# A change to a kernel

A Trainium2 kernel in raw Bass. Each change is traced through the code before it is run; then its result is given, and at the end why.

## The inputs

The reference program's inputs, by name, type and shape:

~~~text
dense_ctx: float32 [512, 16]
ids: int32 [512, 39]
tbl_0: float32 [125000, 16]
tbl_1: float32 [125000, 16]
tbl_2: float32 [1250, 16]
tbl_3: float32 [1250, 16]
tbl_4: float32 [12500, 16]
tbl_5: float32 [1000, 16]
tbl_6: float32 [1250, 16]
tbl_7: float32 [125000, 16]
tbl_8: float32 [1000, 16]
tbl_9: float32 [1000, 16]
tbl_10: float32 [1000, 16]
tbl_11: float32 [1250, 16]
tbl_12: float32 [1250, 16]
tbl_13: float32 [1250, 16]
tbl_14: float32 [1250, 16]
tbl_15: float32 [1250, 16]
tbl_16: float32 [12500, 16]
tbl_17: float32 [1000, 16]
tbl_18: float32 [12500, 16]
tbl_19: float32 [1000, 16]
tbl_20: float32 [1250, 16]
tbl_21: float32 [125000, 16]
tbl_22: float32 [125000, 16]
tbl_23: float32 [125000, 16]
tbl_24: float32 [1250, 16]
tbl_25: float32 [125000, 16]
tbl_26: float32 [125000, 16]
tbl_27: float32 [1000, 16]
tbl_28: float32 [125000, 16]
tbl_29: float32 [12500, 16]
tbl_30: float32 [12500, 16]
tbl_31: float32 [1000, 16]
tbl_32: float32 [1250, 16]
tbl_33: float32 [12500, 16]
tbl_34: float32 [12500, 16]
tbl_35: float32 [125000, 16]
tbl_36: float32 [1250, 16]
tbl_37: float32 [125000, 16]
tbl_38: float32 [1250, 16]
W_top1: float32 [400, 512]
b_top1: float32 [512]
W_top2: float32 [512, 256]
b_top2: float32 [256]
W_top3: float32 [256, 1]
L0_rec_W0: float32 [128, 1521]
L0_rec_b0: float32 [128]
L0_rec_W1: float32 [128, 4992]
L0_rec_b1: float32 [128]
L0_rec_W2: float32 [128, 4992]
L0_rec_b2: float32 [128]
~~~

## The kernel

This version passes the check below.

~~~python
from contextlib import ExitStack
import concourse.bass as bass
from concourse import mybir
F32 = mybir.dt.float32
F32R = mybir.dt.float32r
I32 = mybir.dt.int32
ALU = mybir.AluOpType
ACT = mybir.ActivationFunctionType
AX = mybir.AxisListType
P = 128
BATCH, FIELDS, DIM, HID = 512, 39, 16, 128
CTX = 16
TOP1, TOP2 = 512, 256
TILE_B = P // DIM
TILES = 4
GROUP_B = TILE_B * TILES
GROUP_N = P * TILES
GROUPS = BATCH // GROUP_B
NT = GROUPS * TILES
QUARTERS = P // GROUP_B
PER_Q = -(-FIELDS // QUARTERS)
SHORT_Q = FIELDS - PER_Q * (QUARTERS - 1)
COLS = QUARTERS * PER_Q
REPS, CHUNKS = 3, 7
ROWS = REPS * FIELDS
LAST_ROWS = 2 * FIELDS
HALF = (FIELDS - 1) // 2
BANK_F = 4
BANKS = -(-FIELDS // BANK_F)
LAST_F = FIELDS - BANK_F * (BANKS - 1)
RING = 5
GRAM = FIELDS + 1
ACT_SCALES = (1, 3, 5, 7, 9)
DVE_SCALES = (0, 2, 4, 6, 8)
POOL_SUMS = ((1, 3), (5,), (7,))
DVE_SUMS = ((0, 2), (4,), (6,), (8,))
N_ACT, N_DVE = len(ACT_SCALES), len(DVE_SCALES)
PRODUCTS = TILES * N_ACT
assert N_ACT == N_DVE
N_POOL_SUM, N_CHAIN, N_TAIL = len(POOL_SUMS), len(DVE_SUMS), 4
PAIR_SLOTS = ((1, 2), (1, 3), (1, 4), (2, 0), (2, 1), (2, 3), (2, 4))
LAYER0_SLOTS = ((1, 9), (2, 1), (2, 3), (2, 5), (2, 7), (3, 0), (3, 2))
EARLY = 4
def fields_of(m):
    return BANK_F if m < BANKS - 1 else LAST_F
def tower(nc, dense_ctx, ids, table, bases, W_top1, b_top1, W_top2, b_top2, W_top3,
          W0, b0, W1, b1, W2, b2, out):
    ctx = ExitStack()
    with ctx:
        def sb(name, shape, dt=F32):
            return ctx.enter_context(nc.sbuf_tensor(name, shape, dt))
        def pb(name):
            return ctx.enter_context(nc.psum_tensor(name, [P, 512], F32))
        def sem(name):
            return ctx.enter_context(nc.semaphore(name))
        ident = sb("ident", [P, P])
        mask = sb("mask", [P, TILE_B])
        ids_all = sb("ids_all", [P, GROUPS, PER_Q], I32)
        base = sb("base", [P, PER_Q], I32)
        idx = [sb(f"idx{u}", [P, PER_Q], I32) for u in range(2)]
        emb = [sb(f"emb{u}", [P, PER_Q, DIM]) for u in range(2)]
        embq = [sb(f"embq{u}", [P, DIM, PER_Q]) for u in range(2)]
        embt = [sb(f"embt{u}", [GROUP_B, DIM, COLS]) for u in range(2)]
        x0t = [sb(f"x0t{u}", [P, TILES, COLS]) for u in range(2)]
        x0t3 = sb("x0t3", [P, TILES, ROWS])
        x0r = sb("x0r", [ROWS, GROUP_N])
        late = sb("late", [P, CHUNKS * GROUP_N])
        x1h = [sb(f"x1h{u}", [P, GROUP_N], F32R) for u in range(2)]
        x1l = [sb(f"x1l{u}", [P, GROUP_N], F32R) for u in range(2)]
        w0t = sb("w0t", [ROWS, CHUNKS, HID])
        w1h = sb("w1h", [P, FIELDS * HID], F32R)
        w1l = sb("w1l", [P, FIELDS * HID], F32R)
        w2t = sb("w2t", [P, FIELDS, HID])
        prod = [sb(f"prod{m}", [P, BANK_F * HID]) for m in range(BANKS)]
        acc_d = [sb(f"acc_d{u}", [P, BANK_F * HID]) for u in range(2)]
        acc_p = [sb(f"acc_p{u}", [P, BANK_F * HID]) for u in range(2)]
        x2t = [sb(f"x2t{u}", [P, HID]) for u in range(2)]
        bdiag = [sb(f"bdiag{u}", [P, TILE_B, GRAM]) for u in range(2)]
        gram = sb("gram", [P, GRAM, BATCH])
        z0raw = sb("z0raw", [P, BATCH])
        b0c = sb("b0c", [P, 1])
        b2c = sb("b2c", [P, 1])
        b0s = sb("b0s", [P, 1])
        b2s = sb("b2s", [P, 1])
        wt3 = sb("wt3", [P, TOP2 // P])
        bt1 = sb("bt1", [P, TOP1 // P])
        bt2 = sb("bt2", [P, TOP2 // P])
        dctx = sb("dctx", [P, BATCH // P, CTX])
        yrow = x0r[0:1, :]
        flat = gram[:, :, :].rearrange("p c b -> p (c b)")
        w1raw = flat[:, 0:FIELDS * HID]
        w2raw = flat[:, 5120:5120 + FIELDS * HID]
        w0raw = flat[:, 10240:10240 + FIELDS * FIELDS]
        w0sym = flat[:, 12288:12288 + CHUNKS * ROWS]
        pairs = late[0:ROWS, :].rearrange("p (c n) -> p c n", c=CHUNKS)
        wt1 = late[:, 0:3 * TOP1].rearrange("p (c n) -> p c n", c=3)
        wt2 = late[:, 3 * TOP1:3 * TOP1 + TOP1 // P * TOP2].rearrange("p (c n) -> p c n", n=TOP2)
        wt1c = late[0:CTX, 5 * GROUP_N:6 * GROUP_N]
        dctxt = late[0:CTX, 6 * GROUP_N:7 * GROUP_N]
        z0s, z2s = prod[0], prod[1]
        h1 = [prod[2 + c] for c in range(TOP1 // P)]
        h2 = [prod[6 + c] for c in range(TOP2 // P)]
        x0d = nc.dram_tensor("x0_scratch", [2, 2 * FIELDS, GROUP_N], F32, kind="Internal").ap()
        yb = [pb(f"yb{i}") for i in range(RING)]
        p0 = pb("p0")
        pt = pb("pt")
        pg = pb("pg")
        ids_in = sem("ids_in")
        idx_ready = sem("idx_ready")
        gathered = [sem(f"gathered{u}") for u in range(2)]
        embq_ready = sem("embq_ready")
        embt_in = sem("embt_in")
        weights_in = sem("weights_in")
        w2_in = sem("w2_in")
        small_in = sem("small_in")
        b1_in = sem("b1_in")
        dense_in = sem("dense_in")
        consts = sem("consts")
        w0_sym = sem("w0_sym")
        w_turned = sem("w_turned")
        w_hi = sem("w_hi")
        w_lo = sem("w_lo")
        columns_free = sem("columns_free")
        x0t_in = sem("x0t_in")
        x0t3_ready = sem("x0t3_ready")
        x0_turned = sem("x0_turned")
        x0r_ready = sem("x0r_ready")
        x0d_out = sem("x0d_out")
        rolled_in = [sem(f"rolled_in{h}") for h in range(2)]
        pairs_ready = sem("pairs_ready")
        l0_done = sem("l0_done")
        x1h_ready = sem("x1h_ready")
        x1l_ready = sem("x1l_ready")
        z0_ready = sem("z0_ready")
        bank_ready = sem("bank_ready")
        act_scaled = sem("act_scaled")
        dve_scaled = sem("dve_scaled")
        pool_summed = sem("pool_summed")
        chain_summed = sem("chain_summed")
        tail_summed = sem("tail_summed")
        bdiag_ready = sem("bdiag_ready")
        gram_done = sem("gram_done")
        gram_copied = sem("gram_copied")
        z2_done = sem("z2_done")
        z_ready = sem("z_ready")
        ctx_turned = sem("ctx_turned")
        bias_ready = sem("bias_ready")
        h1_done = sem("h1_done")
        h1_ready = sem("h1_ready")
        h2_done = sem("h2_done")
        h2_ready = sem("h2_ready")
        y_done = sem("y_done")
        y_ready = sem("y_ready")
        y_out = sem("y_out")
        def wait_scaled(eng, T, m):
            if m in ACT_SCALES:
                eng.wait_ge(act_scaled, T * N_ACT + ACT_SCALES.index(m) + 1)
            else:
                eng.wait_ge(dve_scaled, T * N_DVE + DVE_SCALES.index(m) + 1)
        def wait_product_free(eng, T, m):
            for k, ms in enumerate(POOL_SUMS):
                if m in ms:
                    eng.wait_ge(pool_summed, T * N_POOL_SUM + k + 1)
            for k, ms in enumerate(DVE_SUMS):
                if m in ms:
                    eng.wait_ge(chain_summed, T * N_CHAIN + k + 1)
            if m == BANKS - 1:
                eng.wait_ge(tail_summed, T * N_TAIL + 1)
        def at_least(T, n):
            return not isinstance(T, int) or T >= n
        W_BANKS = -(-FIELDS // 4)
        W0_BANKS = -(-CHUNKS // 4)
        TURNS = W0_BANKS + 2 * W_BANKS
        block = ctx.enter_context(nc.Block())
        @block.sync
        def _(sp):
            sp.dma_start(base[:, :], bases).then_inc(ids_in, 16)
            for h in range(QUARTERS):
                n = PER_Q if h < QUARTERS - 1 else SHORT_Q
                sp.dma_start(ids_all[h * GROUP_B:(h + 1) * GROUP_B, :, 0:n],
                             ids[:, h * PER_Q:h * PER_Q + n].rearrange("(g b) i -> b g i", b=GROUP_B)).then_inc(ids_in, 16)
            sp.dma_start(w0raw, W0).then_inc(weights_in, 16)
            sp.dma_start(w1raw, W1).then_inc(weights_in, 16)
            sp.dma_start(w2raw, W2).then_inc(w2_in, 16)
            sp.dma_start(dctx[:, :, :], dense_ctx.rearrange("(c p) n -> p c n", p=P)).then_inc(small_in, 16)
            with nc.allow_non_contiguous_dma(reason="a few bias columns"):
                sp.dma_start(wt3[:, :], W_top3.rearrange("(c p) n -> p (c n)", p=P)).then_inc(small_in, 16)
                sp.dma_start(bt1[:, :], b_top1.rearrange("(c p) -> p c", p=P)).then_inc(small_in, 16)
                sp.dma_start(bt2[:, :], b_top2.rearrange("(c p) -> p c", p=P)).then_inc(small_in, 16)
            def samples(g, u):
                for h in range(QUARTERS):
                    sp.dma_start(embt[u][:, :, h * PER_Q:(h + 1) * PER_Q],
                                 embq[u][h * GROUP_B:(h + 1) * GROUP_B, :, :]).then_inc(embt_in, 16)
            def columns(g, u):
                for t in range(TILES):
                    sp.dma_start(x0t[u][:, t, :], embt[u][t * TILE_B:(t + 1) * TILE_B, :, :]).then_inc(x0t_in, 16)
            def rolled(g, u):
                sp.wait_ge(x0r_ready, g + 1)
                sp.dma_start(x0d[u, :, :], x0r[0:2 * FIELDS, :]).then_inc(x0d_out, 16)
                sp.wait_ge(x0d_out, (g + 1) * 16)
                for h, (c0, c1) in enumerate(((0, EARLY), (EARLY, CHUNKS))):
                    for q in range(REPS):
                        n = c1 - c0 - (1 if q == REPS - 1 and c1 == CHUNKS else 0)
                        first = x0d[u, c0 + CHUNKS * q:c0 + CHUNKS * q + FIELDS, :]
                        row = first.ap[0][0]
                        src = bass.AP(first.tensor, first.offset, [[row, FIELDS], [row, n], [1, GROUP_N]])
                        sp.dma_start(pairs[q * FIELDS:(q + 1) * FIELDS, c0:c0 + n, :], src).then_inc(rolled_in[h], 16)
            def period(g, u, more=2):
                if more > 0:
                    if at_least(g, 1):
                        sp.wait_ge(act_scaled, g * PRODUCTS)
                        sp.wait_ge(dve_scaled, g * PRODUCTS)
                        sp.wait_ge(bdiag_ready, g * PRODUCTS)
                        sp.sem_inc(columns_free, 1)
                    sp.wait_ge(embt_in, (g + 2) * (16 * QUARTERS))
                    columns(g + 1, 1 - u)
                    rolled(g + 1, 1 - u)
                if more > 1:
                    sp.wait_ge(embq_ready, g + 3)
                    samples(g + 2, u)
            sp.wait_ge(embq_ready, 1)
            samples(0, 0)
            sp.wait_ge(embt_in, 16 * QUARTERS)
            columns(0, 0)
            rolled(0, 0)
            sp.wait_ge(embq_ready, 2)
            samples(1, 1)
            period(0, 0)
            period(1, 1)
            with sp.Fori(1, GROUPS // 2 - 1) as it:
                period(it * 2, 0)
                period(it * 2 + 1, 1)
            period(GROUPS - 2, 0, 1)
            sp.wait_ge(l0_done, GROUPS)
            sp.dma_start(wt1, W_top1[0:3 * P, :].rearrange("(c p) n -> p c n", p=P)).then_inc(dense_in, 16)
            sp.dma_start(wt1c, W_top1[3 * P:3 * P + CTX, :]).then_inc(dense_in, 16)
            sp.dma_start(wt2, W_top2.rearrange("(c p) n -> p c n", p=P)).then_inc(dense_in, 16)
            sp.wait_ge(y_ready, 1)
            sp.dma_start(out.rearrange("b n -> n b"), yrow).then_inc(y_out, 16)
            sp.wait_ge(y_out, 16)
        @block.gpsimd
        def _(pool):
            def rows_of(g, u):
                pool.tensor_tensor(idx[u][:, 0:SHORT_Q], ids_all[:, g, 0:SHORT_Q] if isinstance(g, int) else
                                   ids_all[:, bass.ds(g, 1), 0:SHORT_Q].rearrange("p g i -> p (g i)"),
                                   base[:, 0:SHORT_Q], ALU.add).then_inc(idx_ready, 1)
                n = (QUARTERS - 1) * GROUP_B
                pool.tensor_tensor(idx[u][0:n, SHORT_Q:PER_Q], ids_all[0:n, g, SHORT_Q:PER_Q] if isinstance(g, int) else
                                   ids_all[0:n, bass.ds(g, 1), SHORT_Q:PER_Q].rearrange("p g i -> p (g i)"),
                                   base[0:n, SHORT_Q:PER_Q], ALU.add).then_inc(idx_ready, 1)
            def gather(u, i):
                n = P if i < SHORT_Q else (QUARTERS - 1) * GROUP_B
                pool.indirect_dma_start(emb[u][0:n, i, :], None, table[:, :],
                                        bass.IndirectOffsetOnAxis(idx[u][0:n, i:i + 1], 0)).then_inc(gathered[u], 16)
            for u in range(2):
                pool.memset(emb[u][:, :, :], 0.0).then_inc(consts, 1)
            pool.wait_ge(consts, 2)
            pool.wait_ge(ids_in, 16 * (1 + QUARTERS))
            for u in range(2):
                rows_of(u, u)
                pool.wait_ge(idx_ready, 2 * (u + 1))
                for i in range(PER_Q):
                    gather(u, i)
            pool.memset(ident[:, :], 1.0).then_inc(consts, 1)
            pool.memset(mask[:, :], 1.0).then_inc(consts, 1)
            pool.wait_ge(consts, 3)
            pool.affine_select(out=ident[:, :], in_=ident[:, :], compare_op=ALU.is_equal, fill=0.0,
                               base=0, pattern=[[-1, P]], channel_multiplier=1).then_inc(consts, 1)
            pool.wait_ge(consts, 5)
            pool.affine_select(out=mask[:, :], in_=mask[:, :], compare_op=ALU.is_ge, fill=0.0,
                               base=0, pattern=[[-DIM, TILE_B]], channel_multiplier=1).then_inc(consts, 1)
            pool.wait_ge(consts, 6)
            pool.affine_select(out=mask[:, :], in_=mask[:, :], compare_op=ALU.is_ge, fill=0.0,
                               base=DIM - 1, pattern=[[DIM, TILE_B]], channel_multiplier=-1).then_inc(consts, 1)
            pool.wait_ge(consts, 7)
            for u in range(2):
                pool.tensor_copy(bdiag[u][:, :, FIELDS], mask[:, :]).then_inc(consts, 1)
            def tile(g, t, u):
                T = g * TILES + t
                if at_least(T, 2):
                    pool.wait_ge(gram_done, T - 1)
                pool.tensor_tensor(bdiag[t % 2][:, :, 0:FIELDS],
                                   mask[:, :, None].to_broadcast([P, TILE_B, FIELDS]),
                                   x0t[u][:, t, None, 0:FIELDS].to_broadcast([P, TILE_B, FIELDS]),
                                   ALU.mult).then_inc(bdiag_ready, N_ACT)
            def sums(g, t, k):
                T = g * TILES + t
                acc = acc_p[t % 2]
                for m in POOL_SUMS[k]:
                    wait_scaled(pool, T, m)
                if k == 0:
                    if at_least(T, 2):
                        pool.wait_ge(tail_summed, (T - 2) * N_TAIL + 2)
                    a, b = (prod[m][:, :] for m in POOL_SUMS[0])
                    pool.tensor_tensor(acc[:, :], a, b, ALU.add).then_inc(pool_summed, 1)
                else:
                    pool.wait_ge(pool_summed, T * N_POOL_SUM + k)
                    pool.tensor_tensor(acc[:, :], acc[:, :], prod[POOL_SUMS[k][0]][:, :],
                                       ALU.add).then_inc(pool_summed, 1)
            def period(g, u, more):
                pool.wait_ge(x0t_in, (g + 1) * (16 * TILES))
                todo = list(range(PER_Q)) if more else []
                if more:
                    pool.wait_ge(embq_ready, g + 1)
                for t in range(TILES):
                    tile(g, t, u)
                    if more and t == 0:
                        rows_of(g + 2, u)
                    for s in range(N_POOL_SUM):
                        if more and t == 0 and s == 0:
                            pool.wait_ge(idx_ready, 2 * (g + 3))
                        sums(g, t, s)
                        if todo:
                            gather(u, todo.pop(0))
            period(0, 0, True)
            period(1, 1, True)
            with pool.Fori(1, GROUPS // 2 - 1) as it:
                period(it * 2, 0, True)
                period(it * 2 + 1, 1, True)
            period(GROUPS - 2, 0, False)
            period(GROUPS - 1, 1, False)
        @block.scalar
        def _(act):
            with nc.allow_non_contiguous_dma(reason="a few bias columns"):
                act.dma_start(b0c[:, :], b0.rearrange("(p n) -> p n", n=1)).then_inc(small_in, 16)
                act.dma_start(b2c[:, :], b2.rearrange("(p n) -> p n", n=1)).then_inc(small_in, 16)
            act.dma_start(prod[BANKS - 1][:, LAST_F * HID:BANK_F * HID],
                          b1.rearrange("(a h) -> a h", a=1).to_broadcast([P, HID])).then_inc(b1_in, 16)
            for n in range(W0_BANKS + W_BANKS):
                act.wait_ge(w_turned, n + 1)
                if n < W0_BANKS:
                    for i in range(4 * n, min(4 * n + 4, CHUNKS)):
                        rows = ROWS if i < CHUNKS - 1 else LAST_ROWS
                        op = act.activation(w0t[0:rows, i, :], yb[n % RING][0:rows, (i % 4) * HID:(i % 4 + 1) * HID], ACT.Copy)
                    op.then_inc(w_hi, 1)
                else:
                    j = 4 * (n - W0_BANKS)
                    w = min(4, FIELDS - j) * HID
                    act.activation(w1h[:, j * HID:j * HID + w], yb[n % RING][:, 0:w], ACT.Copy).then_inc(w_hi, 1)
            act.wait_ge(small_in, 16 * 6)
            act.activation(b0s[:, :], b0c[:, :], ACT.Copy, scale=float(DIM)).then_inc(bias_ready, 1)
            act.activation(b2s[:, :], b2c[:, :], ACT.Copy, scale=float(DIM)).then_inc(bias_ready, 1)
            def copy_fields(g):
                act.wait_ge(x0_turned, g + 1)
                if at_least(g, 1):
                    act.wait_ge(pairs_ready, g * CHUNKS)
                act.activation(x0r[:, :], pt[0:ROWS, :], ACT.Copy).then_inc(x0r_ready, 1)
            def dims_outside(g, half_g, u):
                act.wait_ge(gathered[u], (half_g + 1) * (16 * PER_Q))
                if at_least(g, 2):
                    act.wait_ge(embt_in, (g - 1) * (16 * QUARTERS))
                act.activation(embq[u][:, :, :], emb[u][:, :, :].rearrange("p i d -> p d i"),
                               ACT.Copy).then_inc(embq_ready, 1)
            def three_times(g, u):
                act.wait_ge(x0t_in, (g + 1) * (16 * TILES))
                if at_least(g, 1):
                    act.wait_ge(x0_turned, g)
                act.activation(x0t3[:, :, :].rearrange("p t (r j) -> p t r j", r=REPS),
                               x0t[u][:, :, None, 0:FIELDS].to_broadcast([P, TILES, REPS, FIELDS]),
                               ACT.Copy).then_inc(x0t3_ready, 1)
            def high_part(g, u):
                act.wait_ge(l0_done, g + 1)
                if at_least(g, 2):
                    act.wait_ge(bank_ready, (g - 1) * (TILES * BANKS))
                act.activation(x1h[u][:, :], p0[:, :], ACT.Identity, bias=b0c[:, :]).then_inc(x1h_ready, 1)
            def copy_gram(T):
                act.wait_ge(gram_done, T + 1)
                act.activation(gram[:, :, bass.ds(T * TILE_B, TILE_B)],
                               pg[:, 0:TILE_B * GRAM].rearrange("p (b c) -> p c b", c=GRAM),
                               ACT.Copy).then_inc(gram_copied, 1)
            def scale(g, t, u, m):
                T = g * TILES + t
                act.wait_ge(bank_ready, T * BANKS + m + 1)
                if at_least(T, 1):
                    wait_product_free(act, T - 1, m)
                for i in range(fields_of(m)):
                    j = BANK_F * m + i
                    op = act.activation(prod[m][:, i * HID:(i + 1) * HID], yb[m % RING][:, i * HID:(i + 1) * HID],
                                        ACT.Copy, scale=x0t[u][:, t, j:j + 1])
                op.then_inc(act_scaled, 1)
            def period(g, half_g, u, more):
                for t in range(TILES):
                    T = g * TILES + t
                    for n, m in enumerate(ACT_SCALES):
                        scale(g, t, u, m)
                        if more > 0 and (t, n) == (0, 2):
                            three_times(g + 1, 1 - u)
                        if more > 0 and (t, n) == (0, 4):
                            copy_fields(g + 1)
                        if more > 0 and (t, n) == (3, 1):
                            high_part(g + 1, 1 - u)
                        if more > 1 and (t, n) == (3, 4):
                            dims_outside(g + 2, half_g + 1, u)
                        if n == 1 and at_least(T, 2):
                            copy_gram(T - 2)
            dims_outside(0, 0, 0)
            dims_outside(1, 0, 1)
            three_times(0, 0)
            copy_fields(0)
            high_part(0, 0)
            period(0, 0, 0, 2)
            period(1, 0, 1, 2)
            with act.Fori(1, GROUPS // 2 - 1) as it:
                period(it * 2, it, 0, 2)
                period(it * 2 + 1, it, 1, 2)
            period(GROUPS - 2, GROUPS // 2 - 1, 0, 1)
            period(GROUPS - 1, GROUPS // 2 - 1, 1, 0)
            copy_gram(NT - 2)
            copy_gram(NT - 1)
            act.wait_ge(ctx_turned, 1)
            act.activation(dctxt, pt[0:CTX, :], ACT.Copy).then_inc(z_ready, 1)
            act.wait_ge(z0_ready, GROUPS)
            act.wait_ge(pool_summed, NT * N_POOL_SUM)
            act.wait_ge(tail_summed, NT * N_TAIL)
            act.activation(z0s[:, :], z0raw[:, :], ACT.Identity, bias=b0s[:, :]).then_inc(z_ready, 1)
            act.wait_ge(z2_done, 1)
            act.activation(z2s[:, :], p0[:, :], ACT.Identity, bias=b2s[:, :]).then_inc(z_ready, 1)
            for c in range(TOP1 // P):
                act.wait_ge(h1_done, c + 1)
                act.activation(h1[c][:, :], yb[c][:, :], ACT.Relu, bias=bt1[:, c:c + 1]).then_inc(h1_ready, 1)
            for c in range(TOP2 // P):
                act.wait_ge(h2_done, c + 1)
                act.activation(h2[c][:, :], (pt, pg)[c][:, :], ACT.Relu, bias=bt2[:, c:c + 1]).then_inc(h2_ready, 1)
            act.wait_ge(y_done, 1)
            act.activation(yrow, p0[0:1, :], ACT.Copy).then_inc(y_ready, 1)
        @block.vector
        def _(dve):
            dve.wait_ge(weights_in, 32)
            step = FIELDS + 1
            def cut(at, n):
                return w0raw[:, at:at + step * (n - 1) + 1:step]
            for s in range(HALF + 1):
                at = (s % CHUNKS) * ROWS + (s // CHUNKS) * FIELDS
                n = FIELDS - s
                if s == 0:
                    dve.tensor_copy(w0sym[:, at:at + FIELDS], cut(0, FIELDS)).then_inc(w0_sym, 1)
                else:
                    dve.tensor_tensor(w0sym[:, at:at + n], cut(s, n), cut(FIELDS * s, n), ALU.add).then_inc(w0_sym, 1)
                    dve.tensor_tensor(w0sym[:, at + n:at + FIELDS], cut(step * n + s - FIELDS, s),
                                      cut(step * n + FIELDS * (s - FIELDS), s), ALU.add).then_inc(w0_sym, 1)
            for n in range(W0_BANKS, TURNS):
                k = n - W0_BANKS
                j = 4 * (k % W_BANKS)
                w = min(4, FIELDS - j) * HID
                dve.wait_ge(w_turned, n + 1)
                if k < W_BANKS:
                    dve.wait_ge(w_hi, n + 1)
                    dve.tensor_tensor(w1l[:, j * HID:j * HID + w], yb[n % RING][:, 0:w],
                                      w1h[:, j * HID:j * HID + w].bitcast(F32), ALU.subtract).then_inc(w_lo, 1)
                else:
                    dve.tensor_copy(w2t[:, j:j + w // HID, :].rearrange("p j h -> p (j h)"),
                                    yb[n % RING][:, 0:w]).then_inc(w_lo, 1)
            def pair_chunk(g, c):
                rows = ROWS if c < CHUNKS - 1 else LAST_ROWS
                if c == 0:
                    dve.wait_ge(x0r_ready, g + 1)
                if c in (0, EARLY):
                    dve.wait_ge(rolled_in[c // EARLY], (g + 1) * (16 * REPS))
                dve.tensor_tensor(pairs[0:rows, c, :], pairs[0:rows, c, :], x0r[0:rows, :],
                                  ALU.mult).then_inc(pairs_ready, 1)
            def low_part(g, u):
                dve.wait_ge(x1h_ready, g + 1)
                dve.scalar_tensor_tensor(out=x1l[u][:, :], in0=p0[:, :], scalar=b0c[:, :],
                                         in1=x1h[u][:, :].bitcast(F32), op0=ALU.add,
                                         op1=ALU.subtract).then_inc(x1l_ready, 1)
            def sum_dims(g):
                dve.wait_ge(l0_done, g + 1)
                dve.tensor_reduce(z0raw[:, bass.ds(g * GROUP_B, GROUP_B)],
                                  p0[:, :].rearrange("p (b d) -> p b d", d=DIM), AX.X,
                                  ALU.add).then_inc(z0_ready, 1)
            def scale(g, t, u, m):
                T = g * TILES + t
                n = fields_of(m)
                dve.wait_ge(bank_ready, T * BANKS + m + 1)
                if at_least(T, 1):
                    wait_product_free(dve, T - 1, m)
                dve.tensor_tensor(prod[m][:, 0:n * HID].rearrange("p (j h) -> p j h", h=HID),
                                  yb[m % RING][:, 0:n * HID].rearrange("p (j h) -> p j h", h=HID),
                                  x0t[u][:, t, BANK_F * m:BANK_F * m + n, None].to_broadcast([P, n, HID]),
                                  ALU.mult).then_inc(dve_scaled, 1)
            def chain_sum(g, t, k):
                T = g * TILES + t
                acc = acc_d[t % 2]
                for m in DVE_SUMS[k]:
                    wait_scaled(dve, T, m)
                if k == 0:
                    if at_least(T, 2):
                        dve.wait_ge(tail_summed, (T - 1) * N_TAIL)
                    a, b = (prod[m][:, :] for m in DVE_SUMS[0])
                    dve.tensor_tensor(acc[:, :], a, b, ALU.add).then_inc(chain_summed, 1)
                else:
                    dve.wait_ge(chain_summed, T * N_CHAIN + k)
                    dve.tensor_tensor(acc[:, :], acc[:, :], prod[DVE_SUMS[k][0]][:, :],
                                      ALU.add).then_inc(chain_summed, 1)
            def tail_sum(T, p, k):
                acc = acc_d[p]
                if k == 0:
                    dve.wait_ge(chain_summed, (T + 1) * N_CHAIN)
                    wait_scaled(dve, T, BANKS - 1)
                    dve.tensor_tensor(acc[:, :], acc[:, :], prod[BANKS - 1][:, :], ALU.add).then_inc(tail_summed, 1)
                    return
                dve.wait_ge(tail_summed, T * N_TAIL + k)
                if k == 1:
                    dve.wait_ge(pool_summed, (T + 1) * N_POOL_SUM)
                    dve.tensor_tensor(acc[:, :], acc[:, :], acc_p[p][:, :], ALU.add).then_inc(tail_summed, 1)
                elif k == 2:
                    dve.tensor_tensor(acc[:, 0:2 * HID], acc[:, 0:2 * HID], acc[:, 2 * HID:4 * HID],
                                      ALU.add).then_inc(tail_summed, 1)
                else:
                    if at_least(T, 2):
                        dve.wait_ge(gram_done, T - 1)
                    dve.tensor_tensor(x2t[p][:, :], acc[:, 0:HID], acc[:, HID:2 * HID],
                                      ALU.add).then_inc(tail_summed, 1)
            def period(g, u, more):
                for t in range(TILES):
                    T = g * TILES + t
                    for n, m in enumerate(DVE_SCALES):
                        scale(g, t, u, m)
                        if n > 0:
                            chain_sum(g, t, n - 1)
                        if n < N_TAIL and at_least(T, 1):
                            tail_sum(T - 1, (t + 1) % 2, n)
                        if more:
                            if (t, n) in PAIR_SLOTS:
                                pair_chunk(g + 1, PAIR_SLOTS.index((t, n)))
                            if (t, n) == (3, 2):
                                low_part(g + 1, 1 - u)
                            if (t, n) == (3, 3):
                                sum_dims(g + 1)
            for c in range(CHUNKS):
                pair_chunk(0, c)
            low_part(0, 0)
            sum_dims(0)
            dve.wait_ge(b1_in, 16)
            period(0, 0, True)
            period(1, 1, True)
            with dve.Fori(1, GROUPS // 2 - 1) as it:
                period(it * 2, 0, True)
                period(it * 2 + 1, 1, True)
            period(GROUPS - 2, 0, True)
            period(GROUPS - 1, 1, False)
            for k in range(N_TAIL):
                tail_sum(NT - 1, (NT - 1) % 2, k)
        @block.tensor
        def _(pe):
            pe.wait_ge(consts, 9)
            pe.wait_ge(w0_sym, 2 * HALF + 1)
            def wait_bank(n):
                if n < W0_BANKS + RING:
                    if n >= RING:
                        pe.wait_ge(w_hi, n - RING + 1)
                else:
                    pe.wait_ge(w_lo, n - RING - W0_BANKS + 1)
            for n in range(TURNS):
                if n >= RING:
                    wait_bank(n)
                if n == W0_BANKS + W_BANKS:
                    pe.wait_ge(w2_in, 16)
                if n < W0_BANKS:
                    for i in range(4 * n, min(4 * n + 4, CHUNKS)):
                        rows = ROWS if i < CHUNKS - 1 else LAST_ROWS
                        op = pe.transpose(yb[n % RING][0:rows, (i % 4) * HID:(i % 4 + 1) * HID],
                                          w0sym[:, i * ROWS:i * ROWS + rows], ident[:, :])
                else:
                    raw = w1raw if n < W0_BANKS + W_BANKS else w2raw
                    j0 = 4 * ((n - W0_BANKS) % W_BANKS)
                    for j in range(j0, min(j0 + 4, FIELDS)):
                        op = pe.transpose(yb[n % RING][:, (j - j0) * HID:(j - j0 + 1) * HID],
                                          raw[:, j * HID:(j + 1) * HID], ident[:, :])
                op.then_inc(w_turned, 1)
            def turn_fields(g, u):
                pe.wait_ge(x0t3_ready, g + 1)
                if at_least(g, 1):
                    pe.wait_ge(x0r_ready, g)
                for t in range(TILES):
                    op = pe.transpose(pt[0:ROWS, t * P:(t + 1) * P], x0t3[:, t, :], ident[:, :])
                op.then_inc(x0_turned, 1)
            def layer0(g, c):
                if c == 0 and at_least(g, 1):
                    pe.wait_ge(x1h_ready, g)
                    pe.wait_ge(x1l_ready, g)
                    pe.wait_ge(z0_ready, g)
                rows = ROWS if c < CHUNKS - 1 else LAST_ROWS
                pe.wait_ge(pairs_ready, g * CHUNKS + c + 1)
                op = pe.matmul(p0[:, :], w0t[0:rows, c, :], pairs[0:rows, c, :],
                               start=(c == 0), stop=(c == CHUNKS - 1))
                if c == CHUNKS - 1:
                    op.then_inc(l0_done, 1)
            def gram_product(T, p):
                pe.wait_ge(tail_summed, (T + 1) * N_TAIL)
                pe.wait_ge(bdiag_ready, (T + 1) * N_ACT)
                if at_least(T, 1):
                    pe.wait_ge(gram_copied, T)
                pe.matmul(pg[:, 0:TILE_B * GRAM], x2t[p][:, :],
                          bdiag[p][:, :, :].rearrange("p b c -> p (b c)"),
                          start=True, stop=True).then_inc(gram_done, 1)
            def layer1_bank(g, t, u, m):
                T = g * TILES + t
                if m >= RING:
                    wait_scaled(pe, T, m - RING)
                elif at_least(T, 1):
                    wait_scaled(pe, T - 1, m + BANKS - RING)
                w = fields_of(m) * HID
                at = BANK_F * m * HID
                cols = slice(t * P, (t + 1) * P)
                hi, lo = x1h[u][:, cols], x1l[u][:, cols]
                pe.matmul(yb[m % RING][:, 0:w], hi, w1h[:, at:at + w], start=True, stop=False)
                pe.matmul(yb[m % RING][:, 0:w], hi, w1l[:, at:at + w], start=False, stop=False)
                pe.matmul(yb[m % RING][:, 0:w], lo, w1h[:, at:at + w], start=False,
                          stop=True).then_inc(bank_ready, 1)
            def period(g, u, more):
                pe.wait_ge(x1h_ready, g + 1)
                pe.wait_ge(x1l_ready, g + 1)
                for t in range(TILES):
                    T = g * TILES + t
                    for m in range(BANKS):
                        layer1_bank(g, t, u, m)
                        if m == 2 and at_least(T, 2):
                            gram_product(T - 2, t % 2)
                        if m == 8 and t == 0 and more:
                            turn_fields(g + 1, 1 - u)
                        if (t, m) in LAYER0_SLOTS and more:
                            layer0(g + 1, LAYER0_SLOTS.index((t, m)))
            turn_fields(0, 0)
            pe.wait_ge(w_hi, W0_BANKS)
            for c in range(CHUNKS):
                layer0(0, c)
            pe.wait_ge(w_hi, W0_BANKS + W_BANKS)
            pe.wait_ge(w_lo, 2 * W_BANKS)
            period(0, 0, True)
            period(1, 1, True)
            with pe.Fori(1, GROUPS // 2 - 1) as it:
                period(it * 2, 0, True)
                period(it * 2 + 1, 1, True)
            period(GROUPS - 2, 0, True)
            period(GROUPS - 1, 1, False)
            pe.wait_ge(small_in, 16 * 6)
            pe.wait_ge(x0r_ready, GROUPS)
            for c in range(BATCH // P):
                op = pe.transpose(pt[0:CTX, c * P:(c + 1) * P], dctx[:, c, :], ident[:, :])
            op.then_inc(ctx_turned, 1)
            gram_product(NT - 2, 0)
            gram_product(NT - 1, 1)
            pe.wait_ge(gram_copied, NT)
            for j in range(FIELDS):
                op = pe.matmul(p0[:, :], w2t[:, j, :], gram[:, j, :], start=(j == 0), stop=(j == FIELDS - 1))
            op.then_inc(z2_done, 1)
            pe.wait_ge(z_ready, 2)
            pe.wait_ge(dense_in, 16 * 3)
            for c in range(TOP1 // P):
                wait_scaled(pe, NT - 1, BANKS - RING + c)
                cols = slice(c * P, (c + 1) * P)
                pe.matmul(yb[c][:, :], wt1[:, 0, cols], z0s[:, :], start=True, stop=False)
                pe.matmul(yb[c][:, :], wt1[:, 1, cols], gram[:, FIELDS, :], start=False, stop=False)
                pe.matmul(yb[c][:, :], wt1c[:, cols], dctxt, start=False, stop=False)
            pe.wait_ge(z_ready, 3)
            for c in range(TOP1 // P):
                pe.matmul(yb[c][:, :], wt1[:, 2, c * P:(c + 1) * P], z2s[:, :], start=False,
                          stop=True).then_inc(h1_done, 1)
            for c in range(TOP1 // P):
                pe.wait_ge(h1_ready, c + 1)
                for o in range(TOP2 // P):
                    op = pe.matmul((pt, pg)[o][:, :], wt2[:, c, o * P:(o + 1) * P], h1[c][:, :],
                                   start=(c == 0), stop=(c == TOP1 // P - 1))
                    if c == TOP1 // P - 1:
                        op.then_inc(h2_done, 1)
            for c in range(TOP2 // P):
                pe.wait_ge(h2_ready, c + 1)
                op = pe.matmul(p0[0:1, :], wt3[:, c:c + 1], h2[c][:, :], start=(c == 0), stop=(c == TOP2 // P - 1))
            op.then_inc(y_done, 1)
_REST = ["W_top1", "b_top1", "W_top2", "b_top2", "W_top3", "L0_rec_W0", "L0_rec_b0",
         "L0_rec_W1", "L0_rec_b1", "L0_rec_W2", "L0_rec_b2"]
def kernel(**inputs):
    import numpy as _np
    import concourse.bacc as _bacc
    from concourse import mybir as _mybir
    from concourse.bass_utils import run_bass_kernel_spmd as _run
    nc = _bacc.Bacc("TRN2", target_bir_lowering=False, num_devices=1,
                     dynamic_dma_scratch_size=8192)
    arrays, aps = {}, {}
    tables = [_np.asarray(inputs[f"tbl_{j}"]) for j in range(FIELDS)]
    begins = [0]
    for t in tables[:-1]:
        begins.append(begins[-1] + t.shape[0])
    begins += [0] * (COLS - FIELDS)
    laid = {"table": _np.concatenate(tables, axis=0),
            "bases": _np.repeat(_np.array(begins, _np.int32).reshape(QUARTERS, PER_Q), GROUP_B, axis=0)}
    for name in ["dense_ctx", "ids", "table", "bases"] + _REST:
        a = _np.ascontiguousarray(laid[name] if name in laid else inputs[name])
        arrays[f"in_{name}_dram"] = a
        aps[name] = nc.dram_tensor(f"in_{name}_dram", a.shape, _mybir.dt.from_np(a.dtype),
                                   kind="ExternalInput").ap()
    out = nc.dram_tensor("out_0_dram", (BATCH, 1), _mybir.dt.float32, kind="ExternalOutput").ap()
    tower(nc, aps["dense_ctx"], aps["ids"], aps["table"], aps["bases"], *[aps[n] for n in _REST], out)
    r = _run(nc, [arrays], core_ids=[0])
    return r.results[0]["out_0_dram"]
~~~

## The check

Each version is built for the chip and then run in the instruction-level simulator with its race detector on. The run must end, and the outputs must be finite and agree with the reference within bounds. A version can fail by a data race, a semaphore race, a deadlock, NaN or inf, wrong values, a read of memory that it has not written, or a refusal by the build. The simulator fills memory that was never written with NaN and refuses most reads of bytes that still belong to an earlier tile.

## Change 1, to the kernel above

~~~diff
--- before.py
+++ after.py
@@ -30,16 +30,21 @@
 LAST_F = FIELDS - BANK_F * (BANKS - 1)
 RING = 5
 GRAM = FIELDS + 1
-ACT_SCALES = (1, 3, 5, 7, 9)
-DVE_SCALES = (0, 2, 4, 6, 8)
-POOL_SUMS = ((1, 3), (5,), (7,))
-DVE_SUMS = ((0, 2), (4,), (6,), (8,))
+ACT_SCALES = (1, 2, 4, 6, 7, 9)
+DVE_SCALES = (0, 3, 5, 8)
+POOL_SUMS = ((1, 2), (4,), (6,))
+DVE_SUMS = ((0, 3), (5,), (7,), (8,))
 N_ACT, N_DVE = len(ACT_SCALES), len(DVE_SCALES)
-PRODUCTS = TILES * N_ACT
-assert N_ACT == N_DVE
 N_POOL_SUM, N_CHAIN, N_TAIL = len(POOL_SUMS), len(DVE_SUMS), 4
-PAIR_SLOTS = ((1, 2), (1, 3), (1, 4), (2, 0), (2, 1), (2, 3), (2, 4))
-LAYER0_SLOTS = ((1, 9), (2, 1), (2, 3), (2, 5), (2, 7), (3, 0), (3, 2))
+CHAIN_AT = {4: 0, 6: 1, 8: 2}
+LAST_CHAIN_AT = 0
+TAIL_AT = {1: 0, 3: 1, 5: 2, 7: 3}
+GRAM_AT = 2
+PAIR_SLOTS = ((0, 6), (0, 8), (1, 2), (1, 6), (2, 0), (2, 4), (2, 8))
+LAYER0_SLOTS = ((1, 1), (1, 4), (1, 7), (2, 1), (2, 5), (2, 8), (3, 3))
+HIGH_SLOT, LOW_SLOT, Z0_SLOT = (3, 4), (3, 5), (3, 8)
+DIMS_SLOT, THREE_SLOT, TURN_SLOT, COPY_SLOT = (2, 1), (3, 1), (3, 5), (3, 7)
+GATHERS_AT_ONCE = 2
 EARLY = 4
 def fields_of(m):
     return BANK_F if m < BANKS - 1 else LAST_F
@@ -62,6 +67,7 @@
         embq = [sb(f"embq{u}", [P, DIM, PER_Q]) for u in range(2)]
         embt = [sb(f"embt{u}", [GROUP_B, DIM, COLS]) for u in range(2)]
         x0t = [sb(f"x0t{u}", [P, TILES, COLS]) for u in range(2)]
+        x0a = sb("x0a", [P, TILES, COLS])
         x0t3 = sb("x0t3", [P, TILES, ROWS])
         x0r = sb("x0r", [ROWS, GROUP_N])
         late = sb("late", [P, CHUNKS * GROUP_N])
@@ -120,8 +126,9 @@
         w_turned = sem("w_turned")
         w_hi = sem("w_hi")
         w_lo = sem("w_lo")
-        columns_free = sem("columns_free")
-        x0t_in = sem("x0t_in")
+        sp_waited = sem("sp_waited")
+        x0a_in = sem("x0a_in")
+        x0t_in = [sem(f"x0t_in{u}") for u in range(2)]
         x0t3_ready = sem("x0t3_ready")
         x0_turned = sem("x0_turned")
         x0r_ready = sem("x0r_ready")
@@ -191,9 +198,9 @@
                 for h in range(QUARTERS):
                     sp.dma_start(embt[u][:, :, h * PER_Q:(h + 1) * PER_Q],
                                  embq[u][h * GROUP_B:(h + 1) * GROUP_B, :, :]).then_inc(embt_in, 16)
-            def columns(g, u):
+            def columns(dst, g, u, done):
                 for t in range(TILES):
-                    sp.dma_start(x0t[u][:, t, :], embt[u][t * TILE_B:(t + 1) * TILE_B, :, :]).then_inc(x0t_in, 16)
+                    sp.dma_start(dst[:, t, :], embt[u][t * TILE_B:(t + 1) * TILE_B, :, :]).then_inc(done, 16)
             def rolled(g, u):
                 sp.wait_ge(x0r_ready, g + 1)
                 sp.dma_start(x0d[u, :, :], x0r[0:2 * FIELDS, :]).then_inc(x0d_out, 16)
@@ -205,26 +212,28 @@
                         row = first.ap[0][0]
                         src = bass.AP(first.tensor, first.offset, [[row, FIELDS], [row, n], [1, GROUP_N]])
                         sp.dma_start(pairs[q * FIELDS:(q + 1) * FIELDS, c0:c0 + n, :], src).then_inc(rolled_in[h], 16)
+            def prepare(g, u):
+                sp.wait_ge(embq_ready, g + 1)
+                samples(g, u)
+                if at_least(g, 1):
+                    sp.wait_ge(x0t3_ready, g)
+                    sp.sem_inc(sp_waited, 1)
+                sp.wait_ge(embt_in, (g + 1) * (16 * QUARTERS))
+                columns(x0a, g, u, x0a_in)
+                rolled(g, u)
             def period(g, u, more=2):
                 if more > 0:
                     if at_least(g, 1):
-                        sp.wait_ge(act_scaled, g * PRODUCTS)
-                        sp.wait_ge(dve_scaled, g * PRODUCTS)
-                        sp.wait_ge(bdiag_ready, g * PRODUCTS)
-                        sp.sem_inc(columns_free, 1)
-                    sp.wait_ge(embt_in, (g + 2) * (16 * QUARTERS))
-                    columns(g + 1, 1 - u)
-                    rolled(g + 1, 1 - u)
+                        sp.wait_ge(act_scaled, g * (TILES * N_ACT))
+                        sp.sem_inc(sp_waited, 1)
+                        sp.wait_ge(dve_scaled, g * (TILES * N_DVE))
+                        sp.wait_ge(bdiag_ready, g * (TILES * N_DVE))
+                    columns(x0t[1 - u], g + 1, 1 - u, x0t_in[1 - u])
                 if more > 1:
-                    sp.wait_ge(embq_ready, g + 3)
-                    samples(g + 2, u)
-            sp.wait_ge(embq_ready, 1)
-            samples(0, 0)
-            sp.wait_ge(embt_in, 16 * QUARTERS)
-            columns(0, 0)
-            rolled(0, 0)
-            sp.wait_ge(embq_ready, 2)
-            samples(1, 1)
+                    prepare(g + 2, u)
+            prepare(0, 0)
+            columns(x0t[0], 0, 0, x0t_in[0])
+            prepare(1, 1)
             period(0, 0)
             period(1, 1)
             with sp.Fori(1, GROUPS // 2 - 1) as it:
@@ -282,7 +291,7 @@
                 pool.tensor_tensor(bdiag[t % 2][:, :, 0:FIELDS],
                                    mask[:, :, None].to_broadcast([P, TILE_B, FIELDS]),
                                    x0t[u][:, t, None, 0:FIELDS].to_broadcast([P, TILE_B, FIELDS]),
-                                   ALU.mult).then_inc(bdiag_ready, N_ACT)
+                                   ALU.mult).then_inc(bdiag_ready, N_DVE)
             def sums(g, t, k):
                 T = g * TILES + t
                 acc = acc_p[t % 2]
@@ -298,7 +307,7 @@
                     pool.tensor_tensor(acc[:, :], acc[:, :], prod[POOL_SUMS[k][0]][:, :],
                                        ALU.add).then_inc(pool_summed, 1)
             def period(g, u, more):
-                pool.wait_ge(x0t_in, (g + 1) * (16 * TILES))
+                pool.wait_ge(x0t_in[u], (g + 2 - u) * (8 * TILES))
                 todo = list(range(PER_Q)) if more else []
                 if more:
                     pool.wait_ge(embq_ready, g + 1)
@@ -310,8 +319,9 @@
                         if more and t == 0 and s == 0:
                             pool.wait_ge(idx_ready, 2 * (g + 3))
                         sums(g, t, s)
-                        if todo:
-                            gather(u, todo.pop(0))
+                        for i in todo[:GATHERS_AT_ONCE]:
+                            gather(u, i)
+                        del todo[:GATHERS_AT_ONCE]
             period(0, 0, True)
             period(1, 1, True)
             with pool.Fori(1, GROUPS // 2 - 1) as it:
@@ -351,12 +361,12 @@
                     act.wait_ge(embt_in, (g - 1) * (16 * QUARTERS))
                 act.activation(embq[u][:, :, :], emb[u][:, :, :].rearrange("p i d -> p d i"),
                                ACT.Copy).then_inc(embq_ready, 1)
-            def three_times(g, u):
-                act.wait_ge(x0t_in, (g + 1) * (16 * TILES))
+            def three_times(g):
+                act.wait_ge(x0a_in, (g + 1) * (16 * TILES))
                 if at_least(g, 1):
                     act.wait_ge(x0_turned, g)
                 act.activation(x0t3[:, :, :].rearrange("p t (r j) -> p t r j", r=REPS),
-                               x0t[u][:, :, None, 0:FIELDS].to_broadcast([P, TILES, REPS, FIELDS]),
+                               x0a[:, :, None, 0:FIELDS].to_broadcast([P, TILES, REPS, FIELDS]),
                                ACT.Copy).then_inc(x0t3_ready, 1)
             def high_part(g, u):
                 act.wait_ge(l0_done, g + 1)
@@ -370,6 +380,8 @@
                                ACT.Copy).then_inc(gram_copied, 1)
             def scale(g, t, u, m):
                 T = g * TILES + t
+                if t == 0 and m == ACT_SCALES[0]:
+                    act.wait_ge(x0t_in[u], (g + 2 - u) * (8 * TILES))
                 act.wait_ge(bank_ready, T * BANKS + m + 1)
                 if at_least(T, 1):
                     wait_product_free(act, T - 1, m)
@@ -381,23 +393,26 @@
             def period(g, half_g, u, more):
                 for t in range(TILES):
                     T = g * TILES + t
-                    for n, m in enumerate(ACT_SCALES):
-                        scale(g, t, u, m)
-                        if more > 0 and (t, n) == (0, 2):
-                            three_times(g + 1, 1 - u)
-                        if more > 0 and (t, n) == (0, 4):
-                            copy_fields(g + 1)
-                        if more > 0 and (t, n) == (3, 1):
+                    for m in range(BANKS):
+                        if m in ACT_SCALES:
+                            scale(g, t, u, m)
+                        if more > 0 and (t, m) == HIGH_SLOT:
                             high_part(g + 1, 1 - u)
-                        if more > 1 and (t, n) == (3, 4):
+                        if more > 1 and (t, m) == DIMS_SLOT:
                             dims_outside(g + 2, half_g + 1, u)
-                        if n == 1 and at_least(T, 2):
+                        if more > 1 and (t, m) == THREE_SLOT:
+                            three_times(g + 2)
+                        if more > 1 and (t, m) == COPY_SLOT:
+                            copy_fields(g + 2)
+                        if m == GRAM_AT and at_least(T, 2):
                             copy_gram(T - 2)
             dims_outside(0, 0, 0)
+            three_times(0)
+            copy_fields(0)
             dims_outside(1, 0, 1)
-            three_times(0, 0)
-            copy_fields(0)
+            three_times(1)
             high_part(0, 0)
+            copy_fields(1)
             period(0, 0, 0, 2)
             period(1, 0, 1, 2)
             with act.Fori(1, GROUPS // 2 - 1) as it:
@@ -471,6 +486,8 @@
             def scale(g, t, u, m):
                 T = g * TILES + t
                 n = fields_of(m)
+                if t == 0 and m == DVE_SCALES[0]:
+                    dve.wait_ge(x0t_in[u], (g + 2 - u) * (8 * TILES))
                 dve.wait_ge(bank_ready, T * BANKS + m + 1)
                 if at_least(T, 1):
                     wait_product_free(dve, T - 1, m)
@@ -478,9 +495,8 @@
                                   yb[m % RING][:, 0:n * HID].rearrange("p (j h) -> p j h", h=HID),
                                   x0t[u][:, t, BANK_F * m:BANK_F * m + n, None].to_broadcast([P, n, HID]),
                                   ALU.mult).then_inc(dve_scaled, 1)
-            def chain_sum(g, t, k):
-                T = g * TILES + t
-                acc = acc_d[t % 2]
+            def chain_sum(T, p, k):
+                acc = acc_d[p]
                 for m in DVE_SUMS[k]:
                     wait_scaled(dve, T, m)
                 if k == 0:
@@ -514,19 +530,21 @@
             def period(g, u, more):
                 for t in range(TILES):
                     T = g * TILES + t
-                    for n, m in enumerate(DVE_SCALES):
-                        scale(g, t, u, m)
-                        if n > 0:
-                            chain_sum(g, t, n - 1)
-                        if n < N_TAIL and at_least(T, 1):
-                            tail_sum(T - 1, (t + 1) % 2, n)
-                        if more:
-                            if (t, n) in PAIR_SLOTS:
-                                pair_chunk(g + 1, PAIR_SLOTS.index((t, n)))
-                            if (t, n) == (3, 2):
-                                low_part(g + 1, 1 - u)
-                            if (t, n) == (3, 3):
-                                sum_dims(g + 1)
+                    for m in range(BANKS):
+                        if m in DVE_SCALES:
+                            scale(g, t, u, m)
+                        if m == LAST_CHAIN_AT and at_least(T, 1):
+                            chain_sum(T - 1, (t + 1) % 2, N_CHAIN - 1)
+                        if m in CHAIN_AT:
+                            chain_sum(T, t % 2, CHAIN_AT[m])
+                        if m in TAIL_AT and at_least(T, 1):
+                            tail_sum(T - 1, (t + 1) % 2, TAIL_AT[m])
+                        if more and (t, m) in PAIR_SLOTS:
+                            pair_chunk(g + 1, PAIR_SLOTS.index((t, m)))
+                        if more and (t, m) == LOW_SLOT:
+                            low_part(g + 1, 1 - u)
+                        if more and (t, m) == Z0_SLOT:
+                            sum_dims(g + 1)
             for c in range(CHUNKS):
                 pair_chunk(0, c)
             low_part(0, 0)
@@ -539,6 +557,7 @@
                 period(it * 2 + 1, 1, True)
             period(GROUPS - 2, 0, True)
             period(GROUPS - 1, 1, False)
+            chain_sum(NT - 1, (NT - 1) % 2, N_CHAIN - 1)
             for k in range(N_TAIL):
                 tail_sum(NT - 1, (NT - 1) % 2, k)
         @block.tensor
@@ -568,7 +587,7 @@
                         op = pe.transpose(yb[n % RING][:, (j - j0) * HID:(j - j0 + 1) * HID],
                                           raw[:, j * HID:(j + 1) * HID], ident[:, :])
                 op.then_inc(w_turned, 1)
-            def turn_fields(g, u):
+            def turn_fields(g):
                 pe.wait_ge(x0t3_ready, g + 1)
                 if at_least(g, 1):
                     pe.wait_ge(x0r_ready, g)
@@ -588,7 +607,7 @@
                     op.then_inc(l0_done, 1)
             def gram_product(T, p):
                 pe.wait_ge(tail_summed, (T + 1) * N_TAIL)
-                pe.wait_ge(bdiag_ready, (T + 1) * N_ACT)
+                pe.wait_ge(bdiag_ready, (T + 1) * N_DVE)
                 if at_least(T, 1):
                     pe.wait_ge(gram_copied, T)
                 pe.matmul(pg[:, 0:TILE_B * GRAM], x2t[p][:, :],
@@ -615,25 +634,26 @@
                     T = g * TILES + t
                     for m in range(BANKS):
                         layer1_bank(g, t, u, m)
-                        if m == 2 and at_least(T, 2):
+                        if m == GRAM_AT and at_least(T, 2):
                             gram_product(T - 2, t % 2)
-                        if m == 8 and t == 0 and more:
-                            turn_fields(g + 1, 1 - u)
-                        if (t, m) in LAYER0_SLOTS and more:
+                        if (t, m) == TURN_SLOT and more > 1:
+                            turn_fields(g + 2)
+                        if (t, m) in LAYER0_SLOTS and more > 0:
                             layer0(g + 1, LAYER0_SLOTS.index((t, m)))
-            turn_fields(0, 0)
+            turn_fields(0)
             pe.wait_ge(w_hi, W0_BANKS)
             for c in range(CHUNKS):
                 layer0(0, c)
+            turn_fields(1)
             pe.wait_ge(w_hi, W0_BANKS + W_BANKS)
             pe.wait_ge(w_lo, 2 * W_BANKS)
-            period(0, 0, True)
-            period(1, 1, True)
+            period(0, 0, 2)
+            period(1, 1, 2)
             with pe.Fori(1, GROUPS // 2 - 1) as it:
-                period(it * 2, 0, True)
-                period(it * 2 + 1, 1, True)
-            period(GROUPS - 2, 0, True)
-            period(GROUPS - 1, 1, False)
+                period(it * 2, 0, 2)
+                period(it * 2 + 1, 1, 2)
+            period(GROUPS - 2, 0, 1)
+            period(GROUPS - 1, 1, 0)
             pe.wait_ge(small_in, 16 * 6)
             pe.wait_ge(x0r_ready, GROUPS)
             for c in range(BATCH // P):
~~~

### Trace

1. Hunks, in order.
 - Constants: six ACT scales (1,2,4,6,7,9), four DVE scales (0,3,5,8), new sum groups, slot tables, two gathers per slot.
 - `x0a`, [128,4,40] fp32.
 - Semaphores: `columns_free` becomes `sp_waited`; `x0a_in` is new; `x0t_in` is split by parity.
 - SP: `columns(dst, ...)`, `prepare`, and a new `period` that runs x0a, `x0r` and `pairs` two groups ahead.
 - Pool: `bdiag_ready` steps by N_DVE = 4, a parity wait, gathers in twos.
 - ACT: `three_times(g)` reads `x0a`; `x0t_in` wait in `scale`; slots by m; new prologue.
 - DVE: `x0t_in` wait; the last chain sum moves into the next tile, with an extra call at the end.
 - PE: `turn_fields(g + 2)` at (3,5), new layer-0 slots, new prologue.

2. Space. Partition bytes before: small items through x0t3 12136 (embt 5120), x0r 2048, late 14336, x1h and x1l 8192, w0t 3584, three weight buffers 59904, prod 20480, accumulators 8192, x2t 1024, bdiag 2560, gram 81920, z0raw 2048, tail items 304. Total 216728. x0a adds 640, giving 217368. The Trainium skill gives 224 KiB active per partition; less the kernel's 8192 scratch that is 221184. About 3.8 KB remain. Two more semaphores stay below the 256 on the core, of which some are reserved.

3. Are the split x0t counts right? Each group posts 4*16 = 64 on its parity. Waits are `(g + 2 - u) * (8 * TILES)`: g=0 gives 64, g=1,u=1 gives 64, g=2 gives 128, g=15,u=1 gives 512. Exactly eight groups per parity make 512.

4. Can increments for g+2 reach `x0t_in[u]` before the group-g waits pass? They are issued in SP `period(g+1)` after act_scaled (g+1)*24, dve_scaled (g+1)*16 and bdiag_ready (g+1)*16. ACT and DVE wait inside `scale` of t=0, first m; Pool waits at its period start. Each counter therefore implies its engine's wait, and the end of its reads of x0t[u]. bdiag_ready rises by 4 per tile, 16 per group, and PE's `(T + 1) * N_DVE` matches.

5. x0a has one buffer. `prepare(g)` waits `x0t3_ready >= g`, so three_times(g-1) has finished reading. That same instruction had waited x0a_in at g*64, so the next 64 cannot mix with it. The first read, three_times(0), waits for 64 after columns(x0a,0). Closed by `sp.wait_ge(x0t3_ready, g)`.

6. embt[u] now has two readers, x0a and x0t. Does samples(g+2,u) overwrite it while columns(x0t[u], g) still reads? SP waits embq_ready g+3, made by ACT at (2,1) of period g; ACT passed the x0t_in[u] wait at (0,1) and three_times(g) earlier. For samples(2,0): ACT has waited x0t_in[0] >= 64 and x0a_in >= 64. Both readers have landed. `columns(x0t[1-u], g+1)` needs no fresh embt wait, since prepare(g+1) already waited embt_in (g+2)*64 on SP.

7. pairs is a single buffer and rolled(g+2) now runs in period g, while layer0(g+1) is in that period too. rolled(g+2) waits x0r_ready g+3, from copy_fields(g+2) at ACT (3,7). Before it ACT ran high_part(g+1) at (3,4), which waits `l0_done` g+2. It also waits pairs_ready (g+2)*7, covering DVE reads of x0r and the rolled_in waits. In the prologue high_part(0) stands before copy_fields(1), so rolled(1) follows layer0(0). The outgoing x0d DMA of x0r is covered too: pair_chunk waits rolled_in, issued after `x0d_out`.

8. Prologue deadlock? ACT: dims 0, three 0, copy 0, dims 1, three 1, high 0, copy 1. SP: prepare(0) ends at x0r_ready 1, then x0t[0], then prepare(1), whose rolled waits x0r_ready 2. Copy 1 needs x0_turned 2; PE does turn_fields(1) after layer0(0), which needs DVE pairs from rolled(0). three 1 needs x0a_in 128 from SP before rolled(1). No cycle.

9. Middle period g: ACT (2,1) needs gathered. Pool issues 6 gathers in tile 0 and 4 in tile 1 after sums (1,0) and (1,1), needing only tile-1 scales 1, 2, 4. Total ten. ACT (3,1) needs SP's x0a for g+2, started by embq_ready at (2,1); SP's earlier waits concern group g-1 and rolled(g+1), finished at ACT (3,7) of g-1. PE (3,5) needs x0t3_ready from (3,1). ACT (3,4) needs layer0 at (3,3), which needs pair chunk 6 at DVE (2,8). ACT (3,7) needs PE (3,5). Every edge points backwards.

10. Sums. DVE scale 8 of T waits chain k=3 of T-1, run at m=0 of T: earlier on the same queue. Scale 3 needs k=0 (m=4 of T-1), scale 5 needs k=1 (m=6). ACT 7 needs k=2 at m=8 of T-1; ACT 9 needs tail k=0 at m=1. Tail k=0 waits chain_summed T*4, met at m=0. Chain k=0 of T at m=4 uses the other accumulator and waits tail_summed (T-1)*4, made at m=7 of T-1. The end adds chain k=3 for tile 63 before its tails. All products 0 to 9 are summed once: pool 1,2,4,6; chain 0,3,5,7,8; tail 9 with b1.

11. PSUM. Ring rewrites use wait_scaled for whichever engine reads that bank. p0: high_part, then low_part after x1h_ready, then sum_dims later on DVE; layer0(g+1,0) at (1,1) waits all three counters. With g=0 those are 1,1,1, set in the prologue. Can pt be rewritten early? turn_fields(g+2) waits x0r_ready g+2, so copy_fields(g+1) is finished. x0t3 is guarded by x0_turned. x1h[1-u] is rewritten only after bank_ready g*40.

12. Gram: PE after bank 2 of T needs tails of T-2, completed in T-1 at m=7. Pool's tile(T) waits for that product, and the needed pool sums are of T-2. No loop.

13. End: period(13) prepares group 15; period(14,0,1) only loads x0t[1] for group 15. x0_turned and x0r_ready reach 16, l0_done 16, so `wt1` overwrites late safely. Top layers wait scales 5..8 of tile 63 for yb[0..3].

14. Nothing is left open. The riskiest new access is rolled(g+2) into the one pairs buffer during period g; ACT's `act.wait_ge(l0_done, g + 1)` in high_part, ahead of copy_fields, closes it. The forecast is a pass, with residual doubt on the tight space and on an edge missed among many counters.

Verdict before the run: it passes the check (chance of passing: 87 in 100).

### Result

The version passed the check.

## Why change 1 passed

A near version failed with a semaphore race:

~~~text
SemaphoreRace: SP (I-108) increments semaphore 118:x0t_in from 64 to 80 and is not ordered after Pool (I-352)'s wait for it >= 64, which can be met by SP (I-83) (incremented it to 16), SP (I-84) (incremented it to 32), SP (I-85) (incremented it to 48), SP (I-86) (incremented it to 64) and also by SP (I-84) (incremented it to 32), SP (I-85) (incremented it to 48), SP (I-86) (incremented it to 64) and this update: on hardware the wait may pass after either.
~~~

From that version to this one:

~~~diff
--- before.py
+++ after.py
@@ -129,5 +129,5 @@
         sp_waited = sem("sp_waited")
         x0a_in = sem("x0a_in")
-        x0t_in = sem("x0t_in")
+        x0t_in = [sem(f"x0t_in{u}") for u in range(2)]
         x0t3_ready = sem("x0t3_ready")
         x0_turned = sem("x0_turned")
@@ -229,9 +229,9 @@
                         sp.wait_ge(dve_scaled, g * (TILES * N_DVE))
                         sp.wait_ge(bdiag_ready, g * (TILES * N_DVE))
-                    columns(x0t[1 - u], g + 1, 1 - u, x0t_in)
+                    columns(x0t[1 - u], g + 1, 1 - u, x0t_in[1 - u])
                 if more > 1:
                     prepare(g + 2, u)
             prepare(0, 0)
-            columns(x0t[0], 0, 0, x0t_in)
+            columns(x0t[0], 0, 0, x0t_in[0])
             prepare(1, 1)
             period(0, 0)
@@ -308,5 +308,5 @@
                                        ALU.add).then_inc(pool_summed, 1)
             def period(g, u, more):
-                pool.wait_ge(x0t_in, (g + 1) * (16 * TILES))
+                pool.wait_ge(x0t_in[u], (g + 2 - u) * (8 * TILES))
                 todo = list(range(PER_Q)) if more else []
                 if more:
@@ -382,5 +382,5 @@
                 T = g * TILES + t
                 if t == 0 and m == ACT_SCALES[0]:
-                    act.wait_ge(x0t_in, (g + 1) * (16 * TILES))
+                    act.wait_ge(x0t_in[u], (g + 2 - u) * (8 * TILES))
                 act.wait_ge(bank_ready, T * BANKS + m + 1)
                 if at_least(T, 1):
@@ -488,5 +488,5 @@
                 n = fields_of(m)
                 if t == 0 and m == DVE_SCALES[0]:
-                    dve.wait_ge(x0t_in, (g + 1) * (16 * TILES))
+                    dve.wait_ge(x0t_in[u], (g + 2 - u) * (8 * TILES))
                 dve.wait_ge(bank_ready, T * BANKS + m + 1)
                 if at_least(T, 1):
~~~

The reported place is the first trip of SP. In `period(0, 0)`, `columns(x0t[1 - u], g + 1, 1 - u, ...)` issues group 1's copies with no wait on the readers of group 0.

In the near version both groups count on one `x0t_in`. The message shows Pool's wait for 64 met either by I-83 to I-86, or by I-84 to I-86 plus I-108; I-83 to I-86 are likely group 0's four copies and I-108 group 1's first. In the second case the wait would pass without I-83, so it does not prove `x0t[0]` complete. The rule for DMA increments and a `wait_ge` is that an increment which the wait did not count must be ordered after that wait or after the increments that the wait counted; I-108 is ordered after neither. The Trainium skill's DMA page gives the hardware reason: DMAs in flight that share a semaphore can fill each other's count.

The kernel before the change used one semaphore safely. `three_times` waited for `x0t_in`, and SP's `rolled(0, 0)` waited for the `x0r_ready` that followed, so group 0 had landed. Now `three_times` waits for `x0a_in`, and that proof is gone.

`x0t_in[1 - u]` puts group 1 on its own counter. Group g+2 returns to parity u only after SP waits for `act_scaled`, `dve_scaled` and `bdiag_ready` at (g+1) times 24, 16 and 16. Each engine raises its counter after its own wait.

The trace in hindsight. The forecast was right. Steps 3 and 4 decided it: 64 increments per group on its parity, and reuse only after all three readers. They did not name the lost link through `three_times`, but the split counts they checked close it.

Step 9 is false in "needing only tile-1 scales 1, 2, 4": in a middle trip Pool's first sum of tile 1 also waits for `tail_summed` at (T-2)*4+2, and `tile` waits for `gram_done` at T-1. Both concern tile T-2, so no cycle follows. The count of 217368 bytes recomputes.

The pass settles the doubts about space and a missed edge for the build and simulator; the chip was not run.

To carry over. When a change moves a consumer to another buffer and semaphore, check whether its old wait was what kept two in-flight DMA groups on one semaphore apart. If it was, see that each group in flight has its own counter and that a counter's reuse follows every waiter or the increments that the waiters counted.
